# A change to a kernel

A Trainium2 kernel in raw Bass. Each change is traced through the code before it is run; then its result is given, and at the end why.

## The inputs

From the reference program:

~~~python
kernel_name = 'mk_gnn_resnorm_d2_gnn_r8_c187a4'
~~~

The reference program's inputs, by name, type and shape:

~~~text
x: float32 [12500, 64]
src: int32 [200000]
dst: int32 [200000]
edge_attr_16: float32 [200000, 16]
L0_gnn_W1: float32 [144, 64]
L0_gnn_b1: float32 [64]
L0_gnn_W2: float32 [144, 64]
L0_gnn_b2: float32 [64]
L0_gnn_W3: float32 [144, 64]
L0_gnn_b3: float32 [64]
L1_gnn_W1: float32 [64, 64]
L1_gnn_b1: float32 [64]
L1_gnn_W2: float32 [64, 64]
L1_gnn_b2: float32 [64]
~~~

## The kernel

This version passes the check below. Parts that the changes do not touch are left out, as marked.

~~~python
import itertools
from contextlib import ExitStack
import concourse.bass as bass
from concourse import mybir
F32 = mybir.dt.float32
BF16 = mybir.dt.bfloat16
FP8 = mybir.dt.float8e4
FP16 = mybir.dt.float16
U8 = mybir.dt.uint8
I32 = mybir.dt.int32
ALU = mybir.AluOpType
ACT = mybir.ActivationFunctionType
# ... lines 13 to 15 left out
def bass_gnn_resnorm(nc, x, src, dst, edge_attr, W, b, out):
    N, D = x.shape
    E, ED = edge_attr.shape
    P = 128
    TILES = 8
    GROUP = TILES * P
    GROUPS = -(-E // GROUP)
    GROUPS += GROUPS % 2
    WINDOW = 128
    WINDOWS = -(-N // WINDOW)
# ... lines 26 to 29 left out
    BATCH = TURN * TURNS
    BATCHES = -(-N // BATCH)
    NODES = max(BATCHES * BATCH, N - 1 + WINDOW, WINDOWS * WINDOW)
# ... lines 33 to 38 left out
    DENSE = 20
    SCATTERED = (DENSE * BATCH * E // N - GROUP) // (2 * GROUP) * 2
    LOOSE = GROUPS - SCATTERED
    BLOCKS = -(-N // P)
    CHUNKS = 7
    CHUNK = BLOCKS // CHUNKS
# ... lines 45 to 48 left out
    assert BLOCKS == CHUNK * CHUNKS and BLOCKS * P == BATCHES * BATCH and BATCHES == 4 * CHUNKS
# ... lines 50 to 57 left out
    SPAN = 4
    BINS = BATCH // SPAN
    PER_WINDOW = 16
    WIDTH = SPAN * PER_WINDOW
    COLUMNS = BLOCKS * SPAN
    PIECE = BLOCKS * WIDTH
    RING = 6
    BUILT = DENSE * CHUNKS
    assert CHUNKS * WIDTH == BATCH and COLUMNS <= 512
    POSITIONS = DENSE * CHUNKS
# ... lines 68 to 85 left out
    for plan in (first_plan, later_plan):
        plan.group_of = {q: i for i, q in enumerate(plan.group_at)}
        assert len(plan.group_of) == LOOSE
        plan.opens = {d: min(q for q, at in enumerate(plan.chunk_at) if at and at[0] == d) for d in range(DENSE)}
        plan.closes = {d: max(q for q, at in enumerate(plan.chunk_at) if at and at[0] == d) for d in range(DENSE)}
        plan.number = [sum(1 for at in plan.chunk_at[:q] if at) for q in range(plan.span)]
    UNITS = []
    for t in range(first_plan.span):
        if t < SCATTERED:
            UNITS.append((t, t, None))
        if t in first_plan.group_of:
            UNITS.append((t, SCATTERED + first_plan.group_of[t], first_plan.group_of[t]))
    assert sorted(g for _, g, _ in UNITS) == list(range(GROUPS))
    UNIT_OF_GROUP = {g: u for u, (_, g, _) in enumerate(UNITS)}
    EDGE_UNIT_AT = {t: u for u, (t, _, i) in enumerate(UNITS) if i is None}
    LOOSE_UNIT_AT = {t: u for u, (t, _, i) in enumerate(UNITS) if i is not None}
    ADDS_AFTER = list(itertools.accumulate(1 if i is None else 3 for _, _, i in UNITS))
    def units_needed(batch):
        return [UNIT_OF_GROUP[g] for g in range(SCATTERED if batch >= DENSE else 0, need_abs(batch))]
    def first_adds(batch):
        return ADDS_AFTER[max(units_needed(batch))]
    first_plan.start, later_plan.start = {}, {}
    ready = {}
    for batch in range(BATCHES):
        sums = max(UNITS[u][0] for u in units_needed(batch)) + 1
        ready[batch] = max(sums, first_plan.closes[batch] + 1) if batch < DENSE else sums
    at = 0
    for batch in sorted(range(BATCHES), key=lambda batch: ready[batch]):
        at = max(ready[batch], at + 4)
        first_plan.start[batch] = at
    for batch in range(BATCHES):
        later_plan.start[batch] = later_plan.closes[batch] + 1 if batch < DENSE else 0
        if groups_needed(batch):
            later_plan.start[batch] = max(later_plan.start[batch],
                                          later_plan.group_at[groups_needed(batch) - 1] + 1)
    for plan in (first_plan, later_plan):
        plan.order = sorted(range(BATCHES), key=lambda batch: plan.start[batch])
# ... lines 123 to 136 stand in the diff
        def pb(name):
            return ctx.enter_context(nc.psum_tensor(name, [P, 512], F32))
        def sem(name):
            return ctx.enter_context(nc.semaphore(name))
        table_x = nc.dram_tensor("table_x", (BATCHES * BATCH, ROW), BF16).ap()
        table_a = nc.dram_tensor("table_a", (BATCHES * BATCH, ROW), BF16).ap()
        table_b = nc.dram_tensor("table_b", (BATCHES * BATCH, ROW), BF16).ap()
        matrix = nc.dram_tensor("matrix", (DENSE * P, CHUNKS * PIECE), U8).ap()
        key_dram = nc.dram_tensor("key_dram", (SCATTERED * GROUP + P,), F32)
        cut_dram = nc.dram_tensor("cut_dram", (UPPER * P,), I32).ap()
        least_dram = nc.dram_tensor("least_dram", (1, GROUPS), F32).ap()
        wide_dram = nc.dram_tensor("wide_dram", (1, GROUPS), F32).ap()
        broken_dram = nc.dram_tensor("broken_dram", (1, P), F32).ap()
        tables = [table_x, table_a, table_b, table_a, table_b]
        key_flat = key_dram.ap()
        key_rows = key_flat.rearrange("(e o) -> e o", o=1)
        sums_own = sb("sums_own", [P, NODES])
        edge_resid = sb("edge_resid", [P, NODES])
# ... lines 155 to 160 left out
        cut_index = sb("cut_index", [BINS, DENSE], I32)
# ... lines 162 to 165 left out
        onehot = sb("onehot", [P, 2, TILES, WINDOW], BF16)
        count_16 = sb("count_16", [P, WINDOW], BF16)
        iota_x = sb("iota_x", [P, COLUMNS], FP16)
        ident = sb("ident", [P, P])
# ... lines 170 to 181 left out
        assert CHUNK * D == 2 * BATCH
# ... lines 183 to 186 left out
        far_onehot = work[:, 0, :, :].rearrange("p k c -> p (k c)")[:, 0:TILES * WINDOW // 2].bitcast(BF16)
        far_onehot = far_onehot.rearrange("p (j w) -> p j w", j=TILES)
        count_i = onehot[:, :, :, :].rearrange("p k j w -> p (k j w)").bitcast(I32)[:, 0:COLUMNS]
# ... lines 190 to 193 left out
        ring_words = RING * (P + COLUMNS) // 2
        ring = build[:, 0:ring_words].bitcast(BF16).rearrange("p (r c) -> p r c", r=RING)
        outside, x_i, lane_i, bin_i, lane_f0, lane_f1, x_f0, x_f1 = (
            build[:, ring_words + n * BINS:ring_words + (n + 1) * BINS] for n in range(8))
        key_i = outside.bitcast(I32)
        x_i, lane_i, bin_i = (of.bitcast(I32) for of in (x_i, lane_i, bin_i))
        lane_f, x_f = (lane_f0, lane_f1), (x_f0, x_f1)
        key_tile = build[0:BINS, ring_words + 8 * BINS:ring_words + 8 * BINS + P]
        assert ring_words + 8 * BINS + P <= 6 * BATCH
# ... lines 203 to 206 left out
        by_group, at = of_words(sums_own, 0, pairs, 2 * GROUP)
        by_group_f, at = of_words(sums_own, at, pairs, 2 * GROUP)
        hot_low, at = of_words(sums_own, 0, P, hot_words)
        at = max(at, 4 * GROUP)
        dst_i, at = of_words(sums_own, at, P, GROUPS * TILES)
        dst_f, at = of_words(sums_own, at, P, GROUPS * TILES)
        line_f, at = of_words(sums_own, at, P, LINE + HALO)
        key_f, at = of_words(sums_own, at, P, LINE + NEAR_HALO)
        step_f, at = of_words(sums_own, at, P, LINE + HALO)
        hot_high, at = of_words(sums_own, at, P, SAMPLES * UPPER // 2 + 1)
        low_f, at = of_words(sums_own, at, P, SAMPLES)
        high_f, at = of_words(sums_own, at, P, SAMPLES)
        high_i, at = of_words(sums_own, at, P, SAMPLES)
        hist, at = of_words(sums_own, at, P, UPPER)
        prefix_a, at = of_words(sums_own, at, P, UPPER)
        prefix_b, at = of_words(sums_own, at, P, UPPER)
        cuts, at = of_words(sums_own, at, P, UPPER)
        cuts_i, at = of_words(sums_own, at, P, UPPER)
        verdict, at = of_words(sums_own, at, P, 12)
        bounds, at = of_words(sums_own, at, pairs, 6)
        below, at = of_words(sums_own, at, P, P)
        ones, at = of_words(sums_own, at, P, P)
        pad, at = of_words(sums_own, at, 1, P)
        assert at <= NODES
        by_group, dst_i, cuts_i, high_i = (of.bitcast(I32) for of in (by_group, dst_i, cuts_i, high_i))
# ... lines 232 to 235 left out
        line_dst, at = of_words(spare, 0, P, LINE + HALO)
        line_src, at = of_words(spare, at, P, LINE + NEAR_HALO)
        bin_line, at = of_words(spare, at, P, LINE + NEAR_HALO)
        lane_line, at = of_words(spare, at, P, LINE + NEAR_HALO)
        near_32, at = of_words(spare, at, P, GROUPS * TILES)
        least_all, at = of_words(spare, at, P, GROUPS)
        assert at <= SLOTS * PIECE // 4
        line_dst, line_src, bin_line, lane_line = (of.bitcast(I32) for of in (line_dst, line_src, bin_line, lane_line))
        near_32 = near_32.rearrange("p (g j) -> p g j", j=TILES)
        count_far, at = of_words(spare, 0, P, WINDOW)
        far, at = of_words(spare, at, P, 2 * TILES)
        far = far.rearrange("p (k j) -> p k j", k=2)
        wide_row, at = of_words(spare, at, 1, GROUPS)
        wide_row = wide_row.bitcast(I32)
        index, at = of_words(spare, at, P, 2 * TILES)
# ... lines 251 to 255 left out
        low_bank = [pb(n) for n in ("window", "side", "conv", "dense_sum")]
        pair_bank = [ctx.enter_context(nc.psum_tensor(f"pair{k}", [P, 2, 512], F32)) for k in range(2)]
        window = [low_bank[0], pair_bank[0][:, 0, :]]
        side = [low_bank[1], pair_bank[0][:, 1, :]]
        conv = [low_bank[2], pair_bank[1][:, 0, :]]
        dense_sum = [low_bank[3], pair_bank[1][:, 1, :]]
        x_banks = low_bank
        names = ("dst_in group_in line_in weights_in const const_i cleared prep least_out least_in "
                 "near_ready onehot_ready summed added group_done edge_spread edge_rest edge_split "
# ... lines 265 to 271 left out
                 "key_landed key_turned decode_step decoded bin_hot bin_done evicted").split()
        S = {n: sem(n) for n in names}
# ... lines 274 to 281 left out
        def before(layer, layers=range(LAYERS)):
            return BATCHES * sum(1 for other in layers if other < layer)
        def reach(eng, s, value):
            if not (isinstance(value, int) and value <= 0):
                eng.wait_ge(s, value)
# ... lines 287 to 294 left out
        class Way:
# ... lines 296 to 301 left out
            def adds(self, layer):
                if self.uneven:
                    return GROUPS + 2 * layer * self.many
                return ADDS_AFTER[-1] + 2 * (layer - 1) * self.many
# ... lines 306 to 315 left out
        UNEVEN, EVEN = Way(True), Way(False)
# ... lines 317 to 324 left out
        def steps_at(stages, plan, q):
            for n, batch in enumerate(plan.order):
                if q - plan.start[batch] in stages:
                    stages[q - plan.start[batch]](n, n % 2, nodes_of(batch))
        def all_pairs(eng, group, start, stop):
            def pair_of(pair):
                for k in range(2):
                    group(pair * 2 + k, k)
# ... lines 333 to 335 left out
        LOAD_SLOT = [j % 2 if j < POSITIONS else j % SLOTS for j in range(LAYERS * POSITIONS)]
        LOAD_AFTER, LOAD_COUNT = [], []
        for j, slot in enumerate(LOAD_SLOT):
            earlier = [i for i in range(max(0, j - 2 * SLOTS), j) if LOAD_SLOT[i] == slot]
            LOAD_AFTER.append(earlier[-1] if earlier else None)
            LOAD_COUNT.append(sum(1 for i in range(j + 1) if LOAD_SLOT[i] == slot))
        def stores_of(layer, batches):
            place = {batch: n for n, batch in enumerate(PLANS[layer].order)}
# ... lines 344 to 349 left out
        def table_chunk(table, c):
            return table[c * CHUNK * P:(c + 1) * CHUNK * P, :].rearrange("(b l) d -> l b d", l=P)
        block = ctx.enter_context(nc.Block())
        @block.sync
        def _(sp):
# ... lines 355 to 384 left out
            for layer in range(LAYERS):
                for half in range(2):
                    c = slice(half * D, (half + 1) * D)
                    if layer < GCN1:
# ... lines 389 to 391 left out
                        for part in range(PARTS):
                            loads.append((edge_w[PART_AT[part]:PART_AT[part] + ED, layer, c],
# ... lines 394 to 398 left out
                    for to, of in loads:
                        sp.dma_start(to, of).then_inc(S["weights_in"], 16)
# ... lines 401 to 408 left out
            sp.dma_start(cut_index[:, :], cut_dram[0:DENSE * BINS].rearrange("(d p) -> p d", p=BINS),
# ... lines 410 to 420 left out
            def both_attributes(pair):
                for k in range(2):
                    attributes(pair * 2 + k, pair * 2 + k, k)
            def sources(layer, g, k):
# ... lines 425 to 427 left out
                of = src[bass.ds(g * GROUP, held * TILES)]
                sp.dma_start(index[0:held, k, :], of.rearrange("(p j) -> p j", j=TILES)).then_inc(fetched[k], 16)
# ... lines 430 to 446 left out
            def counts_load(j):
                layer, number = divmod(j, POSITIONS)
                batch, c = [at for at in PLANS[layer].chunk_at if at][number]
                slot = LOAD_SLOT[j]
# ... lines 451 to 455 left out
                elif LOAD_AFTER[j] is None:
                    for k in range(2):
                        sp.wait_ge(window_stored[k], 16 * len(range(k, BUILT, 2)))
                rows = matrix[batch * P:(batch + 1) * P, :].rearrange("l (v s) -> l v s", v=CHUNKS)
                sp.dma_start(counts[:, slot, :].bitcast(U8).rearrange("p (v s) -> p v s", v=CHUNKS),
                             rows[:, :, c * CHUNK * WIDTH:(c + 1) * CHUNK * WIDTH]).then_inc(counts_landed[slot], 16)
            def window_store(w):
                batch, v = divmod(w, CHUNKS)
                sp.wait_ge(S["evicted"], PER_WINDOW // 2 * (w + 1))
                sp.dma_start(matrix[batch * P:(batch + 1) * P, v * PIECE:(v + 1) * PIECE],
                             counts[:, 2 + w % 2, :].bitcast(U8)).then_inc(window_stored[w % 2], 16)
            def parts_load(layer, c):
                for k, value in enumerate(stores_of(layer - 1, batches_of(c))):
                    reach(sp, stored[k], value)
                sp.dma_start(parts[:, c * CHUNK:(c + 1) * CHUNK, :], table_chunk(tables[layer], c)
                             ).then_inc(parts_landed[c], 16)
            def stores_at(layer, q):
                plan = PLANS[layer]
                for n, batch in enumerate(plan.order):
                    if q - plan.start[batch] == STORE_STEP[layer]:
                        store_of(layer)(n, n % 2, nodes_of(batch), batch == BATCHES - 1)
            def first_attributes(t):
                for of, at in ((LOOSE_UNIT_AT, t + 1), (EDGE_UNIT_AT, t + 2)):
                    if at in of:
                        u = of[at]
                        attributes(u, UNITS[u][1], u % 2)
            sp.wait_ge(S["uneven_ready"], 1)
            is_uneven = sp.value_load(uneven[0:1, 0:1], min_val=0, max_val=1)
            with sp.If(is_uneven > 0):
# ... lines 485 to 487 left out
                for layer in range(LAYERS):
                    for g in range(2):
                        sources(layer, g, g)
                    rounds(sp, lambda pair: [sources(layer, pair * 2 + k, k) for k in range(2)], 1, GROUPS // 2 - 1)
# ... lines 492 to 499 left out
            with sp.If(is_uneven < 1):
# ... lines 501 to 503 left out
                for layer in range(LAYERS):
                    plan = PLANS[layer]
                    for q in range(plan.span):
# ... lines 507 to 509 left out
                        if layer == 0:
                            first_attributes(q)
                            if q < BUILT:
                                window_store(q)
                        at = q + (2 if layer == 0 else SLOTS)
                        until = layer * POSITIONS + (plan.number[at] + 1 if at < plan.span else
# ... lines 516 to 522 left out
                        if layer < LAYERS - 1 and c in EARLY:
                            sp.wait_ge(S["counts_used"], layer * POSITIONS + plan.number[q] + 1)
# ... lines 525 to 531 left out
        def _(pool):
# ... lines 533 to 538 left out
            pool.iota(count_i[:, 0:COLUMNS], pattern=[[1, COLUMNS]], base=0, channel_multiplier=0).then_inc(S["const_i"], 1)
# ... lines 540 to 545 left out
            def gather_keys(d):
                reach(pool, S["key_turned"], d)
                pool.indirect_dma_start(
                    out=key_tile[:, :], out_offset=None, in_=key_rows,
# ... lines 550 to 568 left out
            with pool.If(is_uneven < 1):
# ... lines 570 to 577 left out
                def gather_tile(i, j):
                    if i > 1 and j == 0:
                        pool.wait_ge(S["summed"], LOOSE_UNIT_AT[first_plan.group_at[i - 2]] + 1)
# ... lines 581 to 587 left out
                for t in range(-1, first_plan.span):
                    for of, at in ((LOOSE_UNIT_AT, t), (EDGE_UNIT_AT, t + 1)):
                        if at in of:
                            split_edges(of[at])
                    if t >= 0 and t + CHUNKS in TURN_AT:
                        gather_keys(TURN_AT[t + CHUNKS])
# ... lines 594 to 605 left out
        def _(act):
            def spread_edges(spent):
                def spread(u, k):
                    landings = u // 2 if isinstance(u, int) else (u - k) // 2
                    reach(act, edge_landed[k], landings * 16 + 16)
                    reach(act, spent, u - 1)
                    act.copy(edge_f[:, k, :, 0:ED], edge_in[:, k, :].rearrange("p (j d) -> p j d", d=ED)
                             ).then_inc(S["edge_spread"], 1)
                return spread
# ... lines 615 to 682 left out
            def load_x(c):
                first, last = c * CHUNK * P, min((c + 1) * CHUNK * P, N)
# ... lines 685 to 693 left out
            for c in range(CHUNKS):
                blocks = slice(c * CHUNK, (c + 1) * CHUNK)
                act.wait_ge(x_landed[c % 4], x_loads(c))
                act.copy(parts[:, blocks, 0:D], table_in[c % 4]).then_inc(S["x_high"], 1)
                for q in range(4):
                    first, last = c * CHUNK + q * 4, min(c * CHUNK + q * 4 + 4, (c + 1) * CHUNK)
# ... lines 700 to 704 left out
                act.wait_ge(S["x_low"], c + 1)
                act.dma_start(table_chunk(table_x, c), parts[:, blocks, :]).then_inc(S["x_stored"], 16)
                if c + 4 < CHUNKS:
                    load_x(c + 4)
            act.wait_ge(S["keys_stored"], 16)
            act.wait_ge(S["cuts_in"], 16)
            act.wait_ge(S["uneven_ready"], 1)
            act.copy(sums_own[:, :], zeros[:, :].to_broadcast((P, NODES))).then_inc(S["zeroed"], 1)
            act.wait_ge(S["const"], CONSTANTS)
            act.wait_ge(S["weights_in"], 16 * WEIGHT_LOADS)
            is_uneven = act.value_load(uneven[0:1, 0:1], min_val=0, max_val=1)
            with act.If(is_uneven > 0):
                all_pairs(act, spread_edges(S["group_done"]), 0, GROUPS // 2)
                for layer in range(LAYERS):
                    step_of = whole_phase(stages(UNEVEN, layer))
                    step_of(0)
                    rounds(act, step_of, 1, HALF)
            with act.If(is_uneven < 1):
# ... lines 723 to 735 stand in the diff
                    for k, value in enumerate(stores_of(layer - 1, batches_of(c))):
                        reach(act, stored[k], value)
                    act.dma_start(parts[:, c * CHUNK:(c + 1) * CHUNK, :], table_chunk(tables[layer], c)
                                  ).then_inc(parts_landed[c], 16)
                spread(0, 0)
                for t in range(first_plan.span):
                    steps_at(stages(EVEN, 0), first_plan, t)
# ... lines 743 to 757 stand in the diff
                    for q in range(POSITIONS):
                        if q < trail(layer - 1):
                            steps_at(stages(EVEN, layer - 1), last, last.span + q)
                            for c in LATE:
                                finished = max(last.start[n] for n in batches_of(c)) + STORE_STEP[layer - 1] + 1
                                if q == max(finished - last.span, 0):
                                    late_parts(layer, c)
                        steps_at(stages(EVEN, layer), later_plan, q)
                for q in range(trail(LAYERS - 1)):
                    steps_at(stages(EVEN, LAYERS - 1), later_plan, POSITIONS + q)
        @block.vector
        def _(dve):
            dve.memset(by_group[96:pairs, :], -1).then_inc(S["cleared"], 1)
            dve.memset(line_src[96:P, LINE:LINE + NEAR_HALO], NOWHERE).then_inc(S["cleared"], 1)
            dve.memset(dst_i[:, FULL * TILES:GROUPS * TILES], -1).then_inc(S["cleared"], 1)
            dve.memset(index_all[:, LOOSE - 1, :], 0).then_inc(S["cleared"], 1)
            dve.memset(pad[:, :], 511.0).then_inc(S["cleared"], 1)
# ... lines 775 to 780 left out
            dve.tensor_scalar(ident[:, :], count_i[:, 0:P], 0.0, None, ALU.is_equal).then_inc(S["const"], 1)
            dve.tensor_scalar(below[:, :], count_i[:, 0:P], 0.0, None, ALU.is_gt).then_inc(S["const"], 1)
            dve.wait_ge(S["const"], 3)
            dve.tensor_scalar(center.rearrange("p (h j) -> p h j", h=2),
                              ident[D:2 * D, D:2 * D].unsqueeze(1).to_broadcast((D, 2, D)),
# ... lines 786 to 789 left out
            dve.tensor_copy(iota_x[:, :], count_i[:, 0:COLUMNS]).then_inc(S["const"], 1)
# ... lines 791 to 795 left out
            pair = "p (k e) -> p k e"
# ... lines 797 to 799 left out
            dve.tensor_reduce(bounds[:, 2:4], by_group_f.rearrange(pair, k=2), AX.X, ALU.max).then_inc(S["prep"], 1)
# ... lines 801 to 805 left out
            dve.tensor_reduce(bounds[:, 0:2], held.rearrange(pair, k=2), AX.X, ALU.min).then_inc(S["prep"], 1)
# ... lines 807 to 809 left out
            dve.tensor_scalar(bounds[:, 4:6], bounds[:, 2:4], float(WINDOW), None, ALU.is_ge).then_inc(S["prep"], 1)
# ... lines 811 to 831 left out
            then(dve.tensor_scalar(line_dst, line_dst, SPAN - 1, None, ALU.bitwise_and))
            then(dve.scalar_tensor_tensor(out=key_f, in0=line_src, scalar=float(SPAN), in1=line_dst[:, near_own],
# ... lines 834 to 840 left out
            dve.tensor_copy(hist, pair_bank[0][:, 0, 0:UPPER]).then_inc(S["hist_held"], 1)
            dve.wait_ge(S["prefix_ready"], 1)
            then(dve.memset(prefix_a[:, 0:1], 0.0))
            then(dve.tensor_copy(prefix_a[:, 1:UPPER], pair_bank[1][:, 0, 0:UPPER - 1]))
            of, to = prefix_a, prefix_b
            shift_by = 1
            while shift_by < UPPER:
                then(dve.tensor_copy(to[:, 0:shift_by], of[:, 0:shift_by]))
                then(dve.tensor_tensor(to[:, shift_by:UPPER], of[:, shift_by:UPPER], of[:, 0:UPPER - shift_by], ALU.add))
                of, to = to, of
                shift_by *= 2
            then(dve.tensor_tensor(cuts, pair_bank[1][:, 1, 0:UPPER], of, ALU.add))
# ... lines 853 to 900 left out
            for c in range(CHUNKS):
                blocks = slice(c * CHUNK, (c + 1) * CHUNK)
# ... lines 903 to 918 left out
            def spread(targets):
                return targets.unsqueeze(2).to_broadcast((P, TILES, WINDOW))
            def each(row):
                return row.unsqueeze(1).to_broadcast((P, TILES, WINDOW))
            def add_edges(bank, at, done, column=0):
                to = edge_resid[0:WIDE, bass.ds(at, WINDOW)]
                dve.tensor_tensor(to, bank[0:WIDE, column:column + WINDOW], to, ALU.add).then_inc(done, 1)
            def add_rows(bank, at, done, count_before):
                to = sums_own[0:D, bass.ds(at, WINDOW)]
                dve.tensor_tensor(to, bank[0:D, 0:WINDOW], to, ALU.add).then_inc(done, 1)
                dve.wait_ge(done, count_before + 1)
                dve.tensor_tensor(to, bank[D:2 * D, 0:WINDOW], to, ALU.add).then_inc(done, 1)
            def group_place(g):
                return dve.value_load(least_row[0:1, bass.ds(g, 1)], min_val=0, max_val=N - 1)
            def add(way, layer, g, k):
                held = g if layer is None else way.adds(layer) + g * 2
                reach(dve, S["summed"], (0 if layer is None else way.first(layer)) + g + 1)
                reach(dve, S["added"], held)
                at = group_place(g if layer is None else way.origin + g)
                if layer is None:
# ... lines 939 to 949 stand in the diff
                    add_edges(window[0], at, S["added"], WINDOW)
                    add_rows(window[0], at, S["added"], held + 1)
            def add_far(layer, g):
                per = 2 if layer is None else 3
                held = g + 1 if layer is None else UNEVEN.adds(layer) + g * 2 + 2
                first = 0 if layer is None else UNEVEN.first(layer)
                wide = dve.value_load(wide_row[0:1, bass.ds(g, 1)], min_val=0, max_val=1)
                with dve.If(wide > 0):
                    reach(dve, S["added"], held)
                    dve.tensor_scalar(far[:, 0, :], of_group(near_32, g), least_all[:, bass.ds(g, 1)], 1.0,
                                      ALU.add, ALU.add).then_inc(S["far_prep"], 1)
                    dve.tensor_scalar(far[:, 1, :], of_group(near_32, g), float(WINDOW), None,
                                      ALU.is_ge).then_inc(S["far_prep"], 1)
                    dve.tensor_scalar(count_far[:, :], count_16[:, :], 1.0, None, ALU.add).then_inc(S["far_prep"], 1)
                    dve.wait_ge(S["far_prep"], 3)
                    dve.tensor_tensor(far[:, 0, :], far[:, 0, :], far[:, 1, :], ALU.mult).then_inc(S["far_prep"], 1)
                    dve.wait_ge(S["far_prep"], 4)
                    dve.sem_inc(S["far_added"], per)
                    with dve.Fori(0, WINDOWS) as w:
                        dve.wait_ge(S["far_added"], w * per + per)
                        dve.tensor_tensor(far_onehot[:, :, :], each(count_far[:, :]), spread(far[:, 0, :]),
                                          ALU.is_equal).then_inc(S["far_onehot"], 1)
                        dve.wait_ge(S["far_summed"], w + 1)
                        dve.tensor_scalar(count_far[:, :], count_far[:, :], float(WINDOW), None,
                                          ALU.add).then_inc(S["far_added"], 1)
                        if layer is None:
                            add_edges(side[0], w * WINDOW, S["far_added"])
                        else:
                            add_rows(side[0], w * WINDOW, S["far_added"], w * per + per + 1)
# ... lines 979 to 983 left out
            def hot_group(spent, u, g, k):
                reach(dve, spent, u - 1)
                dve.tensor_tensor(onehot[:, k, :, :], each(count_16[:, :]), spread(of_group(near, g)),
# ... lines 987 to 1007 left out
            def last_sums(layer):
                add(UNEVEN, layer, GROUPS - 1, 1)
                add_far(layer, GROUPS - 1)
                dve.wait_ge(S["added"], GROUPS if layer is None else UNEVEN.adds(layer + 1))
# ... lines 1012 to 1099 left out
                        GCN1: {1: scale, 2: gcn_result, 3: part_rest, 4: part_low},
                        LN2: {1: scale_and_residual, 4: last_result}}[layer]
            dve.wait_ge(S["zeroed"], 2)
            is_uneven = dve.value_load(uneven[0:1, 0:1], min_val=0, max_val=1)
            with dve.If(is_uneven > 0):
                all_pairs(dve, uneven_edges, 0, GROUPS // 2)
                last_sums(None)
                for layer in range(LAYERS):
                    if layer:
                        dve.wait_ge(S["cleared_sums"], layer * BATCHES)
                    all_pairs(dve, uneven_group(layer), 0, GROUPS // 2)
                    last_sums(layer)
                    step_of = whole_phase(stages(UNEVEN, layer))
                    step_of(0)
                    rounds(dve, step_of, 1, HALF)
            with dve.If(is_uneven < 1):
                done = [0]
                def next_step(ins):
# ... lines 1118 to 1127 stand in the diff
                    next_step(dve.tensor_scalar(bin_i, key_i, 16, None, ALU.logical_shift_right))
                    next_step(dve.tensor_copy(x_f[d % 2], x_i))
                    first = d * BINS % P
                    middle = min(BINS, P - first)
                    for begin, end, of in ((0, middle, first), (middle, BINS, first - P)):
                        if begin < end:
                            next_step(dve.scalar_tensor_tensor(
                                out=outside[:, begin:end], in0=bin_i[:, begin:end], scalar=-float(of),
                                in1=count_16[:, begin:end], op0=ALU.add, op1=ALU.not_equal))
                    next_step(dve.scalar_tensor_tensor(out=lane_f[d % 2], in0=outside, scalar=float(2 * P),
                                                       in1=lane_i, op0=ALU.mult, op1=ALU.add))
                def hot_bin(t, i):
                    d, v = divmod(t, CHUNKS)
                    b = v * PER_WINDOW + i
                    number = t * PER_WINDOW + i
                    slot = number % RING
                    reach(dve, S["bin_done"], number - RING + 1)
                    dve.tensor_scalar(ring[:, slot, 0:P], count_16[:, :], lane_f[d % 2][:, b:b + 1], None,
                                      ALU.is_equal).then_inc(S["bin_hot"], 1)
                    dve.tensor_scalar(ring[:, slot, P:P + COLUMNS], iota_x[:, :], x_f[d % 2][:, b:b + 1], None,
                                      ALU.is_equal).then_inc(S["bin_hot"], 1)
                def four_bins(t, i):
                    if t < BUILT:
                        for j in range(4):
                            hot_bin(t, 4 * i + j)
                def unit(u):
                    hot_group(S["summed"], u, UNITS[u][1], u % 2)
                def add_dense(layer, batch, added):
                    to = sums_own[0:D, nodes_of(batch)]
                    D0 = layer * DENSE + batch
                    plan = PLANS[layer]
                    reach(dve, S["counts_used"], layer * POSITIONS + plan.number[plan.closes[batch]] + 1)
                    reach(dve, S["added"], added)
                    bank = dense_sum[0 if layer == 0 else D0 % 2]
                    dve.tensor_tensor(to, bank[0:D, 0:BATCH], to, ALU.add).then_inc(S["dense_added"], 1)
                    dve.wait_ge(S["dense_added"], D0 * 2 + 1)
                    dve.tensor_tensor(to, bank[D:2 * D, 0:BATCH], to, ALU.add).then_inc(S["dense_added"], 1)
                    dve.wait_ge(S["dense_added"], D0 * 2 + 2)
                def adds_at(layer, q, added):
                    for batch in range(DENSE):
# ... lines 1168 to 1191 stand in the diff
                    for q in range(POSITIONS):
                        if q < trail(layer - 1):
                            adds_at(layer - 1, last.span + q, added)
                        if q == later_plan.group_at[0]:
                            dve.wait_ge(S["cleared_sums"], layer * BATCHES)
                        if q - 1 in later_plan.group_of:
                            i = later_plan.group_of[q - 1]
                            add(EVEN, layer, i, i % 2)
                            added = EVEN.adds(layer) + 2 * i + 2
                        if q + 1 in later_plan.group_of:
                            i = later_plan.group_of[q + 1]
                            hot_group(S["summed"], EVEN.first(layer) + i, SCATTERED + i, i % 2)
                        adds_at(layer, q, added)
                        if q < trail(layer - 1):
                            steps_at(stages(EVEN, layer - 1), last, last.span + q)
                        steps_at(stages(EVEN, layer), later_plan, q)
                for q in range(trail(LAYERS - 1)):
                    adds_at(LAYERS - 1, POSITIONS + q, added)
                    steps_at(stages(EVEN, LAYERS - 1), later_plan, POSITIONS + q)
        @block.tensor
        def _(pe):
            pe.wait_ge(S["const"], CONSTANTS)
            for c in range(CHUNKS):
                pe.wait_ge(x_landed[c % 4], x_loads(c))
                for q in range(4):
                    reach(pe, S["x_taken"], 4 * (c - 1) + q + 1)
                    blocks = range(q * 4, min(q * 4 + 4, CHUNK))
                    for i in blocks:
                        ins = pe.transpose(x_banks[q][0:D, (i - q * 4) * P:(i - q * 4 + 1) * P],
                                           table_in[c % 4][:, i, :], ident[:, :])
                    ins.then_inc(S["x_turned"], 1)
                if c == 1:
                    pe.wait_ge(S["hist_hot"], 2)
                    for i in range(SAMPLES):
                        ins = pe.matmul(pair_bank[0][:, 0, 0:UPPER], hot_low[:, i, :], hot_high[:, i, :],
# ... lines 1227 to 1229 left out
                    pe.matmul(pair_bank[1][:, 0, 0:UPPER], ones, hist, start=True, stop=True)
                    pe.matmul(pair_bank[1][:, 1, 0:UPPER], below, hist, start=True, stop=True
# ... lines 1232 to 1236 left out
            def edge_sums(bank, k, hot, column=0):
                for j in range(TILES):
                    ins = pe.matmul(bank[0:D, column:column + WINDOW], edge_bits[:, k, j * WIDE:j * WIDE + D], hot[:, j, :],
                                    start=j == 0, stop=j == TILES - 1)
                return ins
            def high_sums(bank, k, hot, rows):
                for j in range(TILES):
                    pe.matmul(bank[:, 0:WINDOW], row_parts[:, rows, j, 0:2 * D], hot[:, j, :], start=j == 0, stop=False)
            def low_sums(bank, k, hot, rows):
                for j in range(TILES):
                    column = slice((j % 2) * D, (j % 2 + 1) * D)
                    ins = pe.matmul(bank[column, 0:WINDOW], row_parts[:, rows, j, 2 * D:3 * D], hot[:, j, :],
# ... lines 1249 to 1265 left out
            def sums(layer):
                def group(g, k):
                    first = 0 if layer is None else UNEVEN.first(layer)
                    reach(pe, S["onehot_ready"], first + g + 1)
                    if layer is None:
                        reach(pe, S["added"], g - 1)
                        reach(pe, S["edge_split"], g + 1)
                    else:
                        reach(pe, S["added"], UNEVEN.adds(layer) + g * 2 - 2)
# ... lines 1275 to 1279 left out
            def stages(way, layer):
# ... lines 1281 to 1284 left out
                def gate(n):
# ... lines 1286 to 1290 left out
                    if layer == 0:
                        reach(pe, S["added"], first_adds(batch))
                    elif groups_needed(batch):
                        reach(pe, S["added"], EVEN.adds(layer) + 2 * groups_needed(batch))
                def degree(n, k, nodes):
                    if way.single(layer):
                        reach(pe, S["added"], first_adds(PLANS[0].order[n]))
# ... lines 1298 to 1332 left out
                def turn_result(n, k, nodes):
                    reach_alone(pe, S["result_ready"], base + n + 1)
                    for q in range(TURNS):
                        ins = pe.transpose(side[bank[k]][0:TURN, q * D:(q + 1) * D], h_stage[:, k, q * TURN:(q + 1) * TURN],
                                           ident[0:D, 0:D])
                    ins.then_inc(S["turned_ready"], 1)
                return {0: {0: degree, 1: convolve, 2: turn_result},
                        1: {0: degree_and_convolve, 1: turn_result},
                        LN1: {0: convolve, 1: centre, 2: variance, 4: turn_result},
                        GCN1: {0: degree_and_convolve, 2: turn_result},
                        LN2: {0: degree_and_convolve, 2: centre, 3: variance, 5: turn_result}}[layer]
            is_uneven = pe.value_load(uneven[0:1, 0:1], min_val=0, max_val=1)
            with pe.If(is_uneven > 0):
                all_pairs(pe, sums(None), 0, GROUPS // 2)
                for layer in range(LAYERS):
                    if layer:
                        pe.wait_ge(S["result_ready"], before(layer))
                        pe.wait_ge(S["part_rest"], before(layer))
                    all_pairs(pe, sums(layer), 0, GROUPS // 2)
                    pe.wait_ge(S["sums_done"], layer + 2)
                    step_of = whole_phase(stages(UNEVEN, layer))
# ... lines 1354 to 1380 stand in the diff
                    slot = LOAD_SLOT[layer * POSITIONS + PLANS[layer].number[q]]
                    first = q == PLANS[layer].opens[batch] and i == 0
                    pe.matmul(dense_of(layer, batch), parts[:, c * CHUNK + i, 0:2 * D],
                              counts_of(slot, i), start=first, stop=False)
                def dense_of(layer, batch):
                    bank = dense_sum[0 if layer == 0 else (layer * DENSE + batch) % 2]
                    return bank[:, 0:BATCH].rearrange("p (v c) -> p v c", c=WIDTH)
                def counts_of(slot, i):
                    held = counts[:, slot, :].rearrange("p (v b c) -> p v b c", v=CHUNKS, b=CHUNK)
                    return held[:, :, i, :]
                def chunk_ready(layer, q):
                    plan = PLANS[layer]
                    batch, c = plan.chunk_at[q]
                    j = layer * POSITIONS + plan.number[q]
                    D0 = layer * DENSE + batch
                    if batch == 0:
                        reach(pe, parts_landed[c], 16 * layer)
                        pe.wait_ge(S["x_low"], c + 1)
                    pe.wait_ge(counts_landed[LOAD_SLOT[j]], LOAD_COUNT[j] * 16)
                    if q == plan.opens[batch]:
                        reach(pe, S["dense_added"], 2 * (D0 if layer == 0 else max(D0 - 1, DENSE)))
                def chunk_low(layer, q):
                    plan = PLANS[layer]
                    batch, c = plan.chunk_at[q]
                    slot = LOAD_SLOT[layer * POSITIONS + plan.number[q]]
                    for i in range(CHUNK):
                        column = slice((i % 2) * D, (i % 2 + 1) * D)
                        ins = pe.matmul(dense_of(layer, batch)[column, :, :], parts[:, c * CHUNK + i, 2 * D:3 * D],
                                        counts_of(slot, i), start=False,
                                        stop=q == plan.closes[batch] and i >= CHUNK - 2)
# ... lines 1411 to 1436 stand in the diff
                            reach(pe, S["added"], ADDS_AFTER[LOOSE_UNIT_AT[first_plan.group_at[i - 1]]])
                        pe.wait_ge(landed[i % 2], (i // 2 + 1) * TILES * 16)
                        high_sums(window[0], k, onehot[:, k, :, :], i % 2)
                    if has_chunk:
                        chunk_low(0, t)
                    if loose is not None:
                        low_sums(window[0], k, onehot[:, k, :, :], i % 2)
                        edge_sums(window[0], k, onehot[:, k, :, :], WINDOW).then_inc(S["summed"], 1)
                def position(layer, q):
                    chunk_ready(layer, q)
                    for i in range(CHUNK):
                        chunk_high(layer, q, i)
                    if q in later_plan.group_of:
                        g = later_plan.group_of[q]
                        k = g % 2
                        pe.wait_ge(S["onehot_ready"], EVEN.first(layer) + g + 1)
                        reach(pe, S["added"], EVEN.adds(layer) + max(2 * g - 2, 0))
# ... lines 1454 to 1462 left out
                pe.wait_ge(S["evicted"], BUILT * PER_WINDOW // 2)
# ... lines 1464 to 1476 left out
def kernel(**inputs):
# ... lines 1478 to 1483 left out
    for name in _INS:
        a = _np.ascontiguousarray(inputs[name])
        arrays[f"in_{name}_dram"] = a
        args.append(nc.dram_tensor(f"in_{name}_dram", a.shape, _mybir.dt.from_np(a.dtype), kind="ExternalInput").ap())
# ... lines 1488 to 1491 left out
~~~

## The check

Each version is built for the chip and then run in the instruction-level simulator with its race detector on. The run must end, and the outputs must be finite and agree with the reference within bounds. A version can fail by a data race, a semaphore race, a deadlock, NaN or inf, wrong values, a read of memory that it has not written, or a refusal by the build. The simulator fills memory that was never written with NaN and refuses most reads of bytes that still belong to an earlier tile. The race detector takes semaphore waits and drains, with what follows from them, as order. Queue order serves between TensorE's matmuls and transposes, except in the row-tile case below; on another engine it does not order a compute instruction's write after an earlier compute instruction's read, whatever the distance. It also counts as data races, when nothing orders them, two engines on one PSUM bank and 32-partition quadrant, reads included; two matmuls from different row tiles of one tiling mode into one bank and quadrant; and two Pool instructions in which different Q7 cores both read or both write the same 16 partitions, the cores being counted from each operand's start partition. A wait on an engine's compute instruction covers its earlier compute instructions. Most reads of SBUF or PSUM bytes last written under another tensor's name are refused, padding included.

## Change 1, to the kernel above

~~~diff
--- before.py
+++ after.py
@@ -123,14 +123,7 @@
     PLANS = [first_plan] + [later_plan] * (LAYERS - 1)
     def trail(layer):
         return max(PLANS[layer].start.values()) + STORE_STEP[layer] + 3 - PLANS[layer].span
-    PAIRS = []
     TURN_AT = {CHUNKS * d - 3: d for d in range(1, DENSE)}
-    PAIRS.append(("keys", 0))
-    for t in range(BUILT):
-        if t in TURN_AT:
-            PAIRS.append(("keys", TURN_AT[t]))
-        PAIRS.extend(("bins", t * PER_WINDOW // 2 + i) for i in range(PER_WINDOW // 2))
-    PAIR_OF = {use: u for u, use in enumerate(PAIRS)}
     with ExitStack() as ctx:
         def sb(name, shape, dt=F32):
             return ctx.enter_context(nc.sbuf_tensor(name, shape, dt))
@@ -723,13 +716,12 @@
                 spread = spread_edges(S["summed"])
                 def evict(number):
                     w, i = divmod(number, PER_WINDOW // 2)
-                    use = PAIR_OF["bins", number]
                     to = counts[:, 2 + w % 2, :].rearrange("p (b g i c) -> p i b g c", b=BLOCKS, i=2, c=SPAN)
                     act.wait_ge(S["bin_done"], 2 * number + 2)
                     if i == 0:
                         reach(act, window_stored[w % 2], 16 * (w // 2))
                     act.copy(to[:, :, :, i, :],
-                             pair_bank[use % 2][:, :, 0:COLUMNS].rearrange("p i (b c) -> p i b c", c=SPAN),
+                             pair_bank[number % 2][:, :, 0:COLUMNS].rearrange("p i (b c) -> p i b c", c=SPAN),
                              saturate=False).then_inc(S["evicted"], 1)
                 def late_parts(layer, c):
                     act.wait_ge(S["counts_used"], layer * POSITIONS)
@@ -743,15 +735,11 @@
                     if t < BUILT:
                         for i in range(2):
                             evict(t * PER_WINDOW // 2 + i)
-                    if t in LOOSE_UNIT_AT:
-                        spread(LOOSE_UNIT_AT[t], LOOSE_UNIT_AT[t] % 2)
+                    for of, at in ((LOOSE_UNIT_AT, t), (EDGE_UNIT_AT, t + 1)):
+                        if at in of:
+                            spread(of[at], of[at] % 2)
                     if t < BUILT:
-                        for i in range(2, 5):
-                            evict(t * PER_WINDOW // 2 + i)
-                    if t + 1 in EDGE_UNIT_AT:
-                        spread(EDGE_UNIT_AT[t + 1], EDGE_UNIT_AT[t + 1] % 2)
-                    if t < BUILT:
-                        for i in range(5, 8):
+                        for i in range(2, 8):
                             evict(t * PER_WINDOW // 2 + i)
                 for layer in range(1, LAYERS):
                     last = PLANS[layer - 1]
@@ -939,11 +927,10 @@
                     add_edges(window[k], at, S["added"])
                 else:
                     add_rows(window[k], at, S["added"], held)
-            def add_unit(u):
+            def add_unit(u, at):
                 held = ADDS_AFTER[u - 1] if u else 0
                 dve.wait_ge(S["summed"], u + 1)
                 reach(dve, S["added"], held)
-                at = group_place(UNITS[u][1])
                 if UNITS[u][2] is None:
                     add_edges(window[0], at, S["added"], 2 * WINDOW)
                 else:
@@ -1118,10 +1105,11 @@
                     ins.then_inc(S["decode_step"], 1)
                     done[0] += 1
                     dve.wait_ge(S["decode_step"], done[0])
-                def decode(d):
-                    turned_keys = pair_bank[PAIR_OF["keys", d] % 2][:, 0, 0:BINS]
+                def take_keys(d):
+                    turned_keys = low_bank[0][:, 3 * WINDOW:3 * WINDOW + BINS]
                     dve.wait_ge(S["key_turned"], d + 1)
                     dve.tensor_copy(key_i, turned_keys).then_inc(S["decoded"], 1)
+                def decode(d):
                     dve.wait_ge(S["decoded"], d + 1)
                     next_step(dve.tensor_scalar(x_i, key_i, 511, None, ALU.bitwise_and))
                     next_step(dve.tensor_scalar(lane_i, key_i, 9, P - 1, ALU.logical_shift_right, ALU.bitwise_and))
@@ -1168,24 +1156,29 @@
                         if PLANS[layer].closes[batch] + 1 == q:
                             add_dense(layer, batch, added)
                 added = 0
+                places = {}
                 decode(0)
                 unit(0)
+                places[0] = group_place(UNITS[0][1])
                 for t in range(first_plan.span):
+                    four_bins(t, 0)
                     adds_at(0, t, added)
-                    four_bins(t, 0)
-                    if t in TURN_AT:
-                        decode(TURN_AT[t])
                     four_bins(t, 1)
                     for of, at in ((LOOSE_UNIT_AT, t - 1), (EDGE_UNIT_AT, t)):
                         if at in of:
-                            add_unit(of[at])
+                            add_unit(of[at], places.pop(of[at]))
                             added = ADDS_AFTER[of[at]]
                     if t in LOOSE_UNIT_AT:
                         unit(LOOSE_UNIT_AT[t])
                     four_bins(t, 2)
                     if t + 1 in EDGE_UNIT_AT:
                         unit(EDGE_UNIT_AT[t + 1])
+                    for of, at in ((LOOSE_UNIT_AT, t), (EDGE_UNIT_AT, t + 1)):
+                        if at in of:
+                            places[of[at]] = group_place(UNITS[of[at]][1])
                     four_bins(t, 3)
+                    if t in TURN_AT:
+                        decode(TURN_AT[t])
                     steps_at(stages(EVEN, 0), first_plan, t)
                 for layer in range(1, LAYERS):
                     last = PLANS[layer - 1]
@@ -1354,27 +1347,18 @@
                     step_of(0)
                     rounds(pe, step_of, 1, HALF)
             with pe.If(is_uneven < 1):
-                def pair_free(use):
-                    if use > 1:
-                        what, number = PAIRS[use - 2]
-                        if what == "bins":
-                            pe.wait_ge(S["evicted"], number + 1)
-                        else:
-                            pe.wait_ge(S["decoded"], number + 1)
                 def turn_keys(d):
-                    use = PAIR_OF["keys", d]
                     pe.wait_ge(S["key_landed"], 16 * (d + 1))
-                    pair_free(use)
-                    pe.transpose(pair_bank[use % 2][:, 0, 0:BINS], key_tile[:, :], ident[0:BINS, 0:BINS]
+                    pe.transpose(low_bank[0][:, 3 * WINDOW:3 * WINDOW + BINS], key_tile[:, :], ident[0:BINS, 0:BINS]
                                  ).then_inc(S["key_turned"], 1)
                 def sum_bin(t, i):
                     number = t * PER_WINDOW + i
-                    use = PAIR_OF["bins", number // 2]
+                    pair = number // 2
                     slot = number % RING
                     if number % 2 == 0:
-                        pair_free(use)
+                        reach(pe, S["evicted"], pair - 1)
                     pe.wait_ge(S["bin_hot"], 2 * number + 2)
-                    pe.matmul(pair_bank[use % 2][:, number % 2, 0:COLUMNS], ring[:, slot, 0:P],
+                    pe.matmul(pair_bank[pair % 2][:, number % 2, 0:COLUMNS], ring[:, slot, 0:P],
                               ring[:, slot, P:P + COLUMNS], start=True, stop=True).then_inc(S["bin_done"], 1)
                 def chunk_high(layer, q, i):
                     batch, c = PLANS[layer].chunk_at[q]
@@ -1411,26 +1395,28 @@
                     ins.then_inc(S["counts_used"], 1)
                 def first_position(t):
                     has_chunk = first_plan.chunk_at[t] is not None
+                    reach(pe, S["decoded"], 1 + sum(1 for at in TURN_AT if at < t))
+                    if t - 1 in EDGE_UNIT_AT:
+                        reach(pe, S["added"], ADDS_AFTER[EDGE_UNIT_AT[t - 1]])
                     if t in TURN_AT:
                         turn_keys(TURN_AT[t])
                     if t in EDGE_UNIT_AT:
                         u = EDGE_UNIT_AT[t]
                         pe.wait_ge(S["onehot_ready"], u + 1)
                         pe.wait_ge(S["edge_split"], u + 1)
-                        if t - 1 in EDGE_UNIT_AT:
-                            reach(pe, S["added"], ADDS_AFTER[EDGE_UNIT_AT[t - 1]])
                         edge_sums(window[0], u % 2, onehot[:, u % 2, :, :], 2 * WINDOW).then_inc(S["summed"], 1)
-                    if has_chunk:
-                        chunk_ready(0, t)
                     for i in range(PER_WINDOW):
                         if t < BUILT:
                             sum_bin(t, i)
-                        if has_chunk and i < CHUNK:
-                            chunk_high(0, t, i)
+                        if has_chunk and i == PER_WINDOW - CHUNK:
+                            chunk_ready(0, t)
+                        if has_chunk and i >= PER_WINDOW - CHUNK:
+                            chunk_high(0, t, i - (PER_WINDOW - CHUNK))
                     loose = LOOSE_UNIT_AT.get(t)
                     if loose is not None:
                         k = loose % 2
                         i = UNITS[loose][2]
+                        pe.wait_ge(S["decoded"], 1 + sum(1 for at in TURN_AT if at <= t))
                         pe.wait_ge(S["onehot_ready"], loose + 1)
                         pe.wait_ge(S["edge_split"], loose + 1)
                         if i:
~~~

### Trace

1. Hunks in order, without judgement.
- Planning: `PAIRS` and `PAIR_OF` go; `TURN_AT` stays.
- ACT `evict`: reads `pair_bank[number % 2]` instead of the bank that `PAIR_OF` named.
- ACT order: the two `spread` calls join after two evictions, then six evictions follow.
- DVE `add_unit(u, at)`: the place arrives as an argument, so `group_place` moves.
- DVE `decode`: split into `take_keys(d)` (reads `low_bank[0]` from column 3 * WINDOW, increments `decoded`) and `decode(d)` (waits on `decoded`).
- DVE main loop: a `places` dictionary; `four_bins(t, 0)` comes before `adds_at`; `decode` moves to the end of the position.
- PE: `pair_free` goes; `turn_keys` writes `low_bank[0]`; `sum_bin` waits on `evicted`.
- PE `first_position`: new waits on `decoded`, the `added` wait moves up, and `chunk_high` starts at i = PER_WINDOW - CHUNK.

2. Shapes. `CHUNKS * WIDTH == BATCH` with WIDTH = 4 * 16 = 64 gives BATCH = 448 and BINS = 112. BATCHES = 28, so BLOCKS = 28 * 448 / 128 = 98, CHUNK = 14 and COLUMNS = 392. `CHUNK * D == 2 * BATCH` gives D = 64. BUILT = 140. `TURN_AT` is {4: 1, 11: 2, ..., 130: 19}.

3. Do the key columns fit the bank? They run from 384 to 496 out of 512 fp32 words. Loose rows use 0 to 127, loose edges 128 to 255, edge units 256 to 383. The columns are disjoint and within one 2 KiB bank. The transpose is fp32 with a [112, 128] input, so its output is [128, 112] and its identity [112, 112]; this is legal.

4. Pair banks without `PAIR_OF`. Pair 0 uses bank 0, pair 1 bank 1, pair 2 bank 0 again. `reach(pe, S["evicted"], pair - 1)` asks for 1 at pair 2, which is the eviction of pair 0. At pair 1119, the last (140 * 8 - 1), it asks for 1118, the eviction of pair 1117, in the same bank. `evict(number)` waits `bin_done` at 2 * number + 2, both matmuls of that pair. The bank choice agrees on both engines, and the keys no longer take turns in it, so this reuse closes.

5. `chunk_high` indices. With CHUNK = 14, the offset is 2; i runs 2 to 15 and gives 0 to 13. `chunk_ready` is called at i = 2, before the first `chunk_high`. All 14 blocks are still summed, with `first` at index 0.

6. `places`. `places[0]` is filled after `unit(0)`. At position t, `add_unit` pops the loose unit of t - 1 and the edge unit of t; the loop fills the loose unit of t and the edge unit of t + 1 later in each position. So the loose one is filled at t - 1 and the edge one at t - 1 as well. Edge unit 0 at t = 0 comes from the line before the loop. Every pop has its key, since UNITS[0] is (0, 0, None) with SCATTERED above 0.

7. Now the split of `decode`. Before, one function did all: wait `key_turned` at d + 1, copy the keys into `key_i` with `then_inc(S["decoded"], 1)`, then wait `decoded` at d + 1. After the change the first two lines and the copy stand in `take_keys`, and `decode` begins at `dve.wait_ge(S["decoded"], d + 1)`. Question: who calls `take_keys`?

8. The even branch of DVE is visible without a gap from `with dve.If(is_uneven < 1):` to its end: `next_step`, `take_keys`, `decode`, `hot_bin`, `four_bins`, `unit`, `add_dense`, `adds_at`, then the main loop and the layer loop. The hunks fill old lines 1118 to 1127 and 1168 to 1191 entirely. The calls are `decode(0)`, `unit(0)`, `four_bins`, `adds_at`, `add_unit`, `group_place`, `decode(TURN_AT[t])`, `steps_at`. `take_keys` is named only at its definition. The left-out lines are unchanged by the diff, and the name did not exist in them before. So `take_keys` is never called.

9. Is `decoded` raised elsewhere? The only printed increment is the copy inside `take_keys`. In the passing version that copy gave exactly d + 1 after call d, and `pair_free` counted on `decoded` reaching number + 1 at that copy; another source would have broken that meaning. The copy is the sole source in the printed code, and it is no longer emitted.

10. First trip on DVE: `decode(0)` emits `dve.wait_ge(S["decoded"], 1)` as its first instruction. The value is 0 and stays 0. DVE stops there, before any `bin_hot` or `onehot_ready` of this branch.
On PE, `first_position(0)` first emits `reach(pe, S["decoded"], 1 + 0)`, which is also a wait for 1. PE stops too. ACT reaches `evict(0)` and waits for `bin_done` 2, which PE never gives. Pool and SP wait behind these. Nothing on any queue can raise `decoded`, so the wait is for ever.

11. Does the branch run? It depends on `uneven`, computed from the inputs; its computing lines are left out. The kernel's main route is the even one, and the changes time that route, so the drawn inputs most likely take it.

12. Can an earlier fault come first? `turn_keys(0)` writes `low_bank[0]`, which is also `x_banks[0]`, whose readers raise `x_taken`. The wait on the last `x_taken` lies in left-out lines (1232 to 1236, or near 1464), so this is not shown to be a race. A later conflict in that bank between the DVE read of keys and PE writes cannot arise, because that read is not emitted. In the design, `decoded` waits before the loose sums and at the start of each position would cover the PE writes that come after that read. `key_i` would also be read by `decode` without the copy of the keys, but the wait ahead of it never passes.

13. Weighing: the missing call to `take_keys` stops DVE and PE on every schedule of the even branch, at their first wait there. A race at `x_banks[0]` is only possible and rests on unseen lines. The forecast is a hang.

Verdict before the run: it deadlocks (chance of passing: 3 in 100).

### Result

The version deadlocked.

~~~text
DeadlockException: Deadlock detected!
simulate(): machine quiescent with 25 timeline(s) still parked — deadlock:
  core 0 I-12701: parked on SemWait { wait: SyncWait { sync_type: semaphore, id: 176, ant_name: Some("bin_done"), wait_mode: sem_ge_imm, wait_value: Some(2), wait_reg: None }, receive_overhead_ns: 8 }
  core 0 I-20601: parked on SemWait { wait: SyncWait { sync_type: semaphore, id: 174, ant_name: Some("decoded"), wait_mode: sem_ge_imm, wait_value: Some(1), wait_reg: None }, receive_overhead_ns: 7 }
[cut]
~~~

## Trying a fix

Steps 7 to 10 found it. The message's `decoded` wait with value 1 fits `decode(0)` on DVE and `first_position(0)` on PE; the `bin_done` wait with value 2 is ACT's `evict(0)`. The rest is cut. Both missing calls of `take_keys` are needed; the later one belongs after the edge addition.

~~~diff
--- before.py
+++ after.py
@@ -1158,4 +1158,5 @@
                 added = 0
                 places = {}
+                take_keys(0)
                 decode(0)
                 unit(0)
@@ -1169,4 +1170,6 @@
                             add_unit(of[at], places.pop(of[at]))
                             added = ADDS_AFTER[of[at]]
+                    if t in TURN_AT:
+                        take_keys(TURN_AT[t])
                     if t in LOOSE_UNIT_AT:
                         unit(LOOSE_UNIT_AT[t])
~~~

Each `decode(d)` now follows its copy. At a turning position the copy follows the `summed` wait in `add_unit`, so `edge_sums` has left `low_bank[0]`; PE's `decoded` waits hold the next sums. `key_i` stays untouched until `decode`. The remaining risks are the unseen order between the last `x_banks[0]` reads and `turn_keys(0)`, and a loose unit just before a turn. Both are likely covered, so a pass is expected. Chance of passing: 84 in 100.

The patched version passed the check.

The run confirms that the two calls of `take_keys` together let the patched version pass; it was not run on a chip. They cure the fault, and neither was tested alone. No part of the change is given up: the keys stay in `low_bank[0]` and `decode` stays at the end of the position. The forecast guessed at left-out lines for the `x_banks[0]` order and for where loose units fall.

## Why change 1 failed

The deciding rule is that a wait needs an increment which some instruction emits; it comes from the code and the message. Before the change the copy stood inside `decode`, ahead of its own wait, so each call of `decode` supplied the count it asked for. The Trainium skill's page on debugging hangs lists unsatisfiable semaphore waits as a cause, so a chip would hang too (not run).

The trace in hindsight. The forecast was right, for the true cause. Steps 7 to 10 decided it: the split, the search for a caller, the sole increment, the first trip. One detail of step 13 does not fit the order: "at their first wait there" holds for VectorE, but on TensorE `turn_keys(0)` must come before `first_position(0)` (its call is in left-out lines; the repair's `take_keys(0)` needs `key_turned` at 1 first), so its wait on `key_landed` precedes the one on `decoded`. The forecast does not depend on it. Recounted: BATCH 448, BLOCKS 98, COLUMNS 392, pair 1119 waiting for 1118, and `TURN_AT` from 4 to 130 all hold.

Step 11 was a guess about the inputs, and the deadlock at waits that fit the even branch settles it: that branch ran. Step 6 took "SCATTERED above 0" without a printed value. In step 10, "Pool and SP wait behind these" rested partly on left-out lines. Step 12 left a race at `x_banks[0]` open; the patched version keeps the `turn_keys` write to `low_bank[0]`, and the race detector accepted it.

To carry over. When a change splits a helper into a part that increments a semaphore and a part that waits on it, check that the calls of the incrementing part supply the count that each call of the waiting part asks for, in the first trip and in the loop. Where both parts run on one engine, the increment must stand ahead of the wait in program order. Where they run on different engines, it must be reachable without passing that wait.
